# A change to a kernel

A Trainium2 kernel in raw Bass. Each change is traced through the code before it is run; then its result is given, and at the end why.

## The kernel

This version passes the check below. Parts that the changes do not touch are left out, as marked.

~~~python
from contextlib import ExitStack
import numpy as np
import concourse.bass as bass
from concourse import mybir
F32 = mybir.dt.float32
F32R = mybir.dt.float32r
BF16 = mybir.dt.bfloat16
ALU = mybir.AluOpType
ACT = mybir.ActivationFunctionType
AX = mybir.AxisListType
B, S, E = 2, 1024, 128
TOK = B * S
P = 128
H, HD = 16, 8
HQ = 4
NQUAD = H // HQ
NIT = B * NQUAD
HP = P // HQ
KB = S // P
GW = 512
NG = TOK // GW
NPART = 3
# ... lines 23 to 36 left out
class Sems:
    def __init__(self, nc, ctx):
        self.nc, self.ctx = nc, ctx
    def __call__(self, name):
        return self.ctx.enter_context(self.nc.semaphore(name))
# ... lines 42 to 44 left out
def sbuf(nc, ctx):
    return lambda name, shape, dt: ctx.enter_context(nc.sbuf_tensor(name, shape, dt))
def psum(nc, ctx):
    return lambda name, width=GW: ctx.enter_context(nc.psum_tensor(name, [P, width], F32))
# ... lines 49 to 51 left out
        sb, pb, sem = sbuf(nc, ctx), psum(nc, ctx), Sems(nc, ctx)
        Wq, Wk = sb("p0_Wq", [P, P], F32), sb("p0_Wk", [P, P], F32)
        Hs = sb("p0_Hs", [P, ROWS], F32)
        square = sb("p0_square", [P, 2, TOK], F32)
        k2 = sb("p0_k2", [P, TOK], F32)
        rest = sb("p0_rest", [P, 2, TOK], F32)
        part = sb("p0_part", [P, 2, NPART, TOK], BF16)
# ... lines 59 to 61 left out
        (loaded, proj_ready, squared, k2_done, norm_ready, part1, rest_done, part2, part3, norm_step, norm3, stored) = (
            sem(f"p0_{n}") for n in ("loaded", "proj_ready", "squared", "k2_done", "norm_ready", "part1", "rest_done",
                                     "part2", "part3", "norm_step", "norm3", "stored"))
        def grp(g):
            return slice(g * GW, (g + 1) * GW)
        with nc.Block() as block:
            @block.sync
            def _(sp):
                sp.dma_start(Wq[:], wq).then_inc(loaded, 16)
                sp.dma_start(Wk[:], wk).then_inc(loaded, 16)
                sp.dma_start(Hs[:], headsel).then_inc(loaded, 16)
                for g in range(NG):
                    for m, (dst, copies) in enumerate(((QS, NPART), (KS, NPART + 2))):
                        for i, written in enumerate((part1, part2, part3)):
                            sp.wait_ge(written, g * 2 + m + 1)
                            for at in range(i, copies, NPART):
                                sp.dma_start(dst[:, at, :, grp(g)], part[:, m, i, grp(g)]).then_inc(stored, 16)
                    sp.wait_ge(norm_step, g * 3 + 3)
                    sp.wait_ge(norm3, g + 1)
                    sp.dma_start(QN[:, :, grp(g)], npart[0:H, :, grp(g)]).then_inc(stored, 16)
                    sp.dma_start(KN[:, :, grp(g)], npart[ROWS:ROWS + H, :, grp(g)]).then_inc(stored, 16)
                sp.wait_ge(stored, NG * (NPART + NPART + 2 + 2) * 16)
# ... lines 84 to 104 left out
            def _(act):
                for g in range(NG):
                    for m, ps in enumerate((psQ, psK)):
                        act.wait_ge(proj_ready, g * 2 + m + 1)
                        nc.scalar.activation(part[:, m, 0, grp(g)], ps[g % 2][:], ACT.Copy, scale=(1.0, -2.0)[m]).then_inc(part1, 1)
                        nc.scalar.activation(square[:, m, grp(g)], ps[g % 2][:], ACT.Square).then_inc(squared, 1)
                    for m in range(2):
                        act.wait_ge(rest_done, g * 2 + m + 1)
                        nc.scalar.activation(part[:, m, 1, grp(g)], rest[:, m, grp(g)], ACT.Copy).then_inc(part2, 1)
            @block.vector
            def _(dve):
                for g in range(NG):
                    dve.wait_ge(squared, g * 2 + 1)
                    nc.vector.tensor_tensor(rest[:, 0, grp(g)], psQ[g % 2][:], part[:, 0, 0, grp(g)], ALU.subtract).then_inc(rest_done, 1)
                    dve.wait_ge(squared, g * 2 + 2)
                    nc.vector.tensor_scalar(k2[:, grp(g)], psK[g % 2][:], -2.0, None, ALU.mult).then_inc(k2_done, 1)
                    dve.wait_ge(k2_done, g + 1)
                    nc.vector.tensor_tensor(rest[:, 1, grp(g)], k2[:, grp(g)], part[:, 1, 0, grp(g)], ALU.subtract).then_inc(rest_done, 1)
                    dve.wait_ge(norm_ready, g * 2 + 2)
                    norm = psN[g % 2][0:2 * ROWS, :]
                    nc.vector.tensor_copy(npart[:, 0, grp(g)], norm).then_inc(norm_step, 1)
                    dve.wait_ge(norm_step, g * 3 + 1)
                    nc.vector.tensor_tensor(nrest[:, grp(g)], norm, npart[:, 0, grp(g)], ALU.subtract).then_inc(norm_step, 1)
                    dve.wait_ge(norm_step, g * 3 + 2)
                    nc.vector.tensor_copy(npart[:, 1, grp(g)], nrest[:, grp(g)]).then_inc(norm_step, 1)
            @block.gpsimd
            def _(pool):
                for g in range(NG):
                    for m in range(2):
                        pool.wait_ge(part2, g * 2 + m + 1)
                        nc.gpsimd.tensor_tensor(part[:, m, 2, grp(g)], rest[:, m, grp(g)], part[:, m, 1, grp(g)],
                                                ALU.subtract).then_inc(part3, 1)
                    pool.wait_ge(norm_step, g * 3 + 3)
                    nc.gpsimd.tensor_tensor(npart[:, 2, grp(g)], nrest[:, grp(g)], npart[:, 1, grp(g)], ALU.subtract).then_inc(norm3, 1)
# ... lines 139 to 146 left out
def attention_l0(nc, x_dram, wv, gamma, QS, KS, QN, KN, OC, kept, load_ahead):
    NT = len(TILES0)
    RING, LAG = 3, 2
# ... lines 150 to 152 left out
    with ExitStack() as ctx:
        sb, pb, sem = sbuf(nc, ctx), psum(nc, ctx), Sems(nc, ctx)
        QP = [sb(f"a0_QP{s}", [P, HQ, S], BF16) for s in range(2)]
        KP = [sb(f"a0_KP{s}", [P, HQ, S], BF16) for s in range(2)]
        XB = [sb(f"a0_XB{s}", [P, S], F32) for s in range(2)]
        WV = [sb(f"a0_WV{s}", [P, P], F32) for s in range(2)]
        V = [sb(f"a0_V{s}", [P, S], F32) for s in range(2)]
        PR = [sb(f"a0_PR{T}", [P, HQ, S], F32) for T in range(NT)]
        OALL = sb("a0_OALL", [P, NIT, S], F32)
        gam, ng, lo, hi = (sb(f"a0_{n}", [P, H], F32) for n in ("gam", "ng", "lo", "hi"))
        ring = [pb(f"a0_ring{r}", S) for r in range(RING)]
        OUT = pb("a0_OUT", S)
# ... lines 165 to 167 left out
        ring_filled, ring_read, clamped, masked, pv_done, out_read = (
            sem(n) for n in ("ring_filled", "ring_read", "clamped", "masked", "pv_done", "out_read"))
# ... lines 170 to 176 left out
        with nc.Block() as block:
# ... lines 178 to 181 left out
                def load(it):
                    b, q, s = it // NQUAD, it % NQUAD, it % 2
                    tok, heads = slice(b * S, (b + 1) * S), slice(q * HQ, (q + 1) * HQ)
                    got = pack_loaded[s]
                    for r in range(NPART):
                        rows = slice(r, PAIRS, NPART)
                        sp.dma_start(QP[s][rows], QS[heads, :, :, tok].rearrange("h i d t -> (i d) h t")).then_inc(got, 16)
                        sp.dma_start(KP[s][rows], KS[heads, r:r + 3, :, tok].rearrange("h i d t -> (i d) h t")).then_inc(got, 16)
                    sp.dma_start(QP[s][PAIRS:PAIRS + 3], QN[heads, :, tok].rearrange("h i t -> i h t")).then_inc(got, 16)
                    sp.dma_start(KP[s][ONES_ROW:ONES_ROW + 3], KN[heads, :, tok].rearrange("h i t -> i h t")).then_inc(got, 16)
                    sp.dma_start(XB[s][:], x_dram[:, tok]).then_inc(got, 16)
                    sp.dma_start(WV[s][:], wv[q]).then_inc(got, 16)
# ... lines 194 to 210 left out
            def _(pool):
                set_slot(pool, nc.gpsimd, 1)
                def mask(it, T, s):
                    for j in range(HQ):
                        pool.wait_ge(clamped, it * (NT * HQ) + (T * HQ + j + 1))
                        pool.nop(nofuse=True)
                        for kb, c0, n in TILES0[T]:
                            d = PR[T][:, j, c0 + n - P:c0 + n]
                            last = nc.gpsimd.affine_select(out=d, in_=d, compare_op=ALU.is_gt, fill=0.0, base=0,
                                                           pattern=[[-1, P]], channel_multiplier=1)
                        last.then_inc(masked, 1)
                with pool.Fori(0, NIT // 2) as k:
                    for s in range(2):
                        for T in range(NT):
                            mask(k * 2 + s, T, s)
            @block.tensor
            def _(pe):
# ... lines 228 to 244 left out
                def weigh(it, T, s, quarter):
# ... lines 246 to 250 left out
                    for kb, c0, w in TILES0[T]:
                        for a, b in pieces(0, w, GW // 2):
# ... lines 253 to 255 left out
                            for j in range(HQ):
                                rows = slice(j * HP, (j + 1) * HP)
                                last = nc.tensor.matmul(OUT[rows, a:b], V[s][:, kb * P + j * HP:kb * P + (j + 1) * HP],
# ... lines 259 to 287 left out
            def _(act):
                act.wait_ge(gamma_ready, 3)
                def pair(it, b_quad, s, first):
# ... lines 291 to 294 left out
                    for T in range(NT):
                        for j in range(HQ):
# ... lines 297 to 302 left out
                            nc.scalar.activation(PR[T][:, j, 0:WIDTH0[T]], ring[n % RING][:, 0:WIDTH0[T]],
                                                 ACT.Exp, scale=ng[:, head]).then_inc(ring_read, 1)
# ... lines 305 to 310 left out
            def _(dve):
                set_slot(dve, nc.vector, 0)
                dve.wait_ge(gamma_loaded, 16)
                nc.vector.tensor_scalar(ng[:], gam[:], -1.0 / float(np.sqrt(HD)), None, ALU.mult).then_inc(gamma_ready, 1)
                nc.vector.tensor_scalar(lo[:], gam[:], 0.0, None, ALU.is_lt).then_inc(gamma_ready, 1)
                dve.wait_ge(gamma_ready, 2)
                nc.vector.tensor_scalar(hi[:], lo[:], 3.0e38, 1.0, ALU.mult, ALU.add).then_inc(gamma_ready, 1)
# ... lines 318 to 324 left out
                def copy_out(it):
                    dve.wait_ge(pv_done, it * NT + NT)
                    o = OALL[:, bass.ds(it, 1), :] if not isinstance(it, int) else OALL[:, it, :]
                    nc.vector.tensor_copy(o, OUT[:]).then_inc(out_read, 1)
                def pair(it, b_quad, s, first):
                    for T in range(NT):
                        clamp(it, T, s, b_quad)
                        if T == 1 and not first:
                            copy_out(it - 1)
                pair(0, 0, 0, True)
                pair(1, 1, 1, False)
                with dve.Fori(1, NIT // 2) as k:
                    for s in range(2):
# ... lines 338 to 362 stand in the diff
            return t[:, g * GW:(g + 1) * GW]
        with nc.Block() as block:
            @block.sync
            def _(sp):
                if load_ahead is not None:
                    load_ahead(sp)
                if out is not None:
                    for g in range(NG):
                        sp.wait_ge(done, base + g + 1)
                        sp.dma_start(grp(out, g), grp(X, g)).then_inc(stored, 16)
# ... lines 373 to 437 stand in the diff
        sb, pb, sem = sbuf(nc, ctx), psum(nc, ctx), Sems(nc, ctx)
        W = sb("r0_W", [P, NE0], F32)
        bias = sb("r0_bias", [P, NE0], F32)
        tri = sb("r0_tri", [P, NGRP, NGRP], F32)
# ... lines 442 to 452 left out
        loaded, logits, scored, step, turned, copied, kept, stored = (
            sem(f"r0_{n}") for n in ("loaded", "logits", "scored", "step", "turned", "copied", "kept", "stored"))
        with nc.Block() as block:
            @block.sync
            def _(sp):
                sp.dma_start(W[:], gate_w).then_inc(loaded, 16)
                sp.dma_start(bias[:], gate_bias.partition_broadcast(P)).then_inc(loaded, 16)
                sp.dma_start(tri[:], earlier.partition_broadcast(P)).then_inc(loaded, 16)
                for g in range(NG):
                    sp.wait_ge(kept, g + 1)
                    sp.dma_start(routing[:, g * GW:(g + 1) * GW], RT[:, g * GW:(g + 1) * GW]).then_inc(stored, 16)
                sp.wait_ge(stored, 16 * NG)
            @block.tensor
            def _(pe):
                pe.wait_ge(loaded, 48)
                for t in range(NT_TOK):
                    last = nc.tensor.matmul(psL[:, t * NE0:(t + 1) * NE0], X[:, t * P:(t + 1) * P], W[:],
                                            start=True, stop=True)
                last.then_inc(logits, 1)
                pe.wait_ge(copied, 1)
                for t in range(NT_TOK):
                    last = nc.tensor.transpose(psT[t // 4][0:NE0, (t % 4) * P:(t % 4 + 1) * P], rw[:, t], consts["ident"][:])
                    if t % 4 == 3:
                        last.then_inc(turned, 1)
            @block.scalar
            def _(act):
                act.wait_ge(logits, 1)
                nc.scalar.activation(sc[:].rearrange("p t e -> p (t e)"), psL[:], ACT.Sigmoid).then_inc(scored, 1)
            @block.vector
            def _(dve):
# ... lines 483 to 527 left out
def experts_l0(nc, X, Y, routing, w_chunks):
    NW = 3
    NH = 4
# ... lines 531 to 543 left out
    with ExitStack() as ctx:
        sb, pb, sem = sbuf(nc, ctx), psum(nc, ctx), Sems(nc, ctx)
        XH, XL = sb("e0_XH", [P, TOK], F32R), sb("e0_XL", [P, TOK], F32R)
        RAW = [sb(f"e0_RAW{s}", [P, 3, P], F32) for s in range(NW)]
# ... lines 548 to 551 left out
        T = [sb(f"e0_T{s}", [P, GW], F32) for s in range(2)]
# ... lines 553 to 565 left out
        def grp(g):
            return slice(g * GW, (g + 1) * GW)
# ... lines 568 to 570 left out
                def load(c):
                    sp.dma_start(RAW[c % NW][:], w_chunks[c]).then_inc(w_loaded[c % NW], 16)
# ... lines 573 to 696 left out
def project_l1(nc, X, t, mp, late, PR, QS, KS):
    NV = 4
    with ExitStack() as ctx:
        sb, pb, sem = sbuf(nc, ctx), psum(nc, ctx), Sems(nc, ctx)
        W, DEC = t["W"], t["DEC"]
        lat, rest = PR[0:DL + 1, 2].rearrange("p j c -> p (j c)"), PR[:, 0:2].rearrange("p s w c -> p w s c")
        loaded, dec_loaded, first_stored, stored = (t[n] for n in ("loaded", "dec_loaded", "first_stored", "stored"))
        kv = sb("p1_kv", [P, TOK], F32)
        val = sb("p1_val", [P, NV, 2, GW], F32)
        early = sb("p1_early", [P, NV, NPART, S], BF16)
# ... lines 707 to 711 left out
        def grp(g):
            return slice(g * GW, (g + 1) * GW)
        def part(g, w, i):
            return (early, late)[g // 2][:, w, i, g % 2 * GW:(g % 2 + 1) * GW]
        with nc.Block() as block:
# ... lines 717 to 788 left out
            def _(dve):
                dve.wait_ge(dec_loaded, 16)
                for g in range(NG):
                    pos = slice((g % 2) * GW, (g % 2 + 1) * GW)
                    for w in range(NV + 1):
                        if w < NV:
                            if w % 2 == 0:
                                dve.wait_ge(k_ready if w else q_ready, g + 1)
                            src = (psQ if w < 2 else psK)[g % 2]
# ... lines 798 to 805 left out
            def _(pool):
                nc.gpsimd.memset(lat[DL:DL + 1, :], 1.0).then_inc(ones_set, 1)
                pool.wait_ge(ones_set, 1)
                for g in range(2):
                    for w in range(NV):
                        pool.wait_ge(part2, g * NV + w + 1)
                        nc.gpsimd.tensor_tensor(part(g, w, 2), rest[:, w, g % 2], part(g, w, 1), ALU.subtract).then_inc(part3, 1)
NHALF = 2 * NIT
NPR = 3
VC = HD + 1
VW = H * VC
# ... lines 817 to 822 left out
def ahead_l1_attention(nc, ctx, a):
    sb, sem = sbuf(nc, ctx), Sems(nc, ctx)
    return dict(
        W={n: sb(f"p1_{n}", list(a[n].shape), F32) for n in ("wq", "wk", "wv", "down", "upk")},
        WV=sb("p1_WV", [DL + 1, VW], F32), DEC=sb("p1_DEC", [P, 4, S], F32), COR=sb("a1_COR", [P, 2 * S - P], F32),
        ID=sb("a1_ID", [P, P], BF16),
        loaded=sem("p1_loaded"), dec_loaded=sem("p1_dec_loaded"), cor_loaded=sem("cor_loaded"),
        first_stored=sem("p1_first_stored"), stored=[sem(f"p1_stored{b}") for b in range(B)])
def load_ahead_l1_attention(sp, t, a):
    for n, w in t["W"].items():
        sp.dma_start(w[:], a[n]).then_inc(t["loaded"], 16)
    sp.dma_start(t["WV"][:], a["upv"]).then_inc(t["loaded"], 16)
    sp.dma_start(t["DEC"][:], a["decays"].partition_broadcast(P)).then_inc(t["dec_loaded"], 16)
    sp.dma_start(t["COR"][:], a["correct"]).then_inc(t["cor_loaded"], 16)
    sp.dma_start(t["ID"][:], a["ident16"]).then_inc(t["cor_loaded"], 16)
class MaxPacks:
    Q_LOADS, K_LOADS = 8 * 16, 12 * 16
    def __init__(self, nc, ctx, QS, KS):
        sb, sem = sbuf(nc, ctx), Sems(nc, ctx)
        self.QS, self.KS = QS, KS
        self.Q = [sb(f"a1_QM{s}", [P, 2, 2, S], BF16) for s in range(2)]
        self.K = [sb(f"a1_KM{s}", [P, 2, 2, GW], BF16) for s in range(2)]
        self.q_loaded = [sem(f"qm_loaded{s}") for s in range(2)]
        self.k_loaded = [sem(f"km_loaded{s}") for s in range(2)]
    def load_q(self, eng, it):
        b, q, s = it // NQUAD, it % NQUAD, it % 2
        for g in GROUPS:
            heads = slice(q * HQ + g // 2 * 2, q * HQ + g // 2 * 2 + 2)
            for r in range(2):
                rows = slice(g * MROWS + r, (g + 1) * MROWS, 2)
                eng.dma_start(self.Q[s][rows].rearrange("r h a t -> r (h a) t"), self.QS[heads, :, 0:2, :, b * S:(b + 1) * S].rearrange("h a i d t -> (i d) (h a) t"))\
                    .then_inc(self.q_loaded[s], 16)
    def load_k(self, eng, it):
        b, q, s = it // NQUAD, it % NQUAD, it % 2
        for g in GROUPS:
            heads = slice(q * HQ + g // 2 * 2, q * HQ + g // 2 * 2 + 2)
            tok = slice(b * S + g % 2 * GW, b * S + (g % 2 + 1) * GW)
            r0 = g * MROWS
            eng.dma_start(self.K[s][r0:r0 + MROWS:2].rearrange("r h a t -> r (h a) t"), self.KS[heads, :, 0:2, :, tok].rearrange("h a i d t -> (i d) (h a) t"))\
                .then_inc(self.k_loaded[s], 16)
# ... lines 863 to 869 stand in the diff
    NTILE = HQ * KB // 2
    NMAX = NHALF * NTILE
    LEAD = NTILE + 6
    NGROUP = NHALF * NT
# ... lines 874 to 876 left out
    FILL = GW // VW
    NFILL = -(-B * KB // FILL)
# ... lines 879 to 885 left out
    def tile_slot(m):
        return m + sum(tiles_until_turn(h) <= m for h in range(NHALF))
# ... lines 888 to 902 left out
    with ExitStack() as ctx:
        sb, pb, sem = sbuf(nc, ctx), psum(nc, ctx), Sems(nc, ctx)
        QP = [sb(f"a1_QP{s}", [PAIRS + 2, 2, HQ, 2, GW], BF16) for s in range(2)]
        KP = [sb(f"a1_KP{s}", [PAIRS + 2, HQ, 2, S], BF16) for s in range(2)]
        COR, ID, WV, stored = (t[n] for n in ("COR", "ID", "WV", "stored"))
        V = sb("a1_V", [P, B * KB, VW], F32)
        lat, rest = PR[0:DL + 1, 2].rearrange("p j c -> p (j c)"), PR[:, 0:2].rearrange("p s w c -> p w s c")
        junk = sb("a1_junk", [P, 2, S], BF16)
        OST = [sb(f"a1_OST{s}", [P, GW], F32) for s in range(2)]
        SPREAD = sb("a1_SPREAD", [P, 2, GW], F32)
        SUM, INV = ([sb(f"a1_{n}{s}", [HQ * HD, SC], F32) for s in range(2)] for n in ("SUM", "INV"))
# ... lines 914 to 922 stand in the diff
            "out_stored", "out_fetched", "inverse_stored", "inverse_spread"))
        ones_loaded, out_clear, s_filled, s_read, m_filled, m_read, masked, pv_done, out_read, neg_done, m_rows, inverse_done, scaled, mid_done, low_done, v_ready, v_kept = (
            sem(n) for n in ("ones_loaded", "out_clear", "s_filled", "s_read", "m_filled", "m_read", "masked", "pv_done", "out_read",
                             "neg_done", "m_rows", "inverse_done", "scaled", "mid_done", "low_done", "v_ready", "v_kept"))
        def load_pack_q(eng, it):
            b, q, s = it // NQUAD, it % NQUAD, it % 2
# ... lines 929 to 945 left out
        with nc.Block() as block:
            @block.sync
            def _(sp):
                def max_rows(h):
                    s = h // 2 % 2
                    sp.wait_ge(m_read, turn_slots[h] + 1)
                    for i in range(2):
                        sp.dma_start(QP[s][PAIRS + i:PAIRS + i + 1, h % 2].rearrange("p j a t -> p (j a t)"), MT[:, i, :]).then_inc(m_rows, 16)
                def store(h):
                    sp.wait_ge(out_read, h + 1)
# ... lines 956 to 969 left out
                def spread_inverse(h):
                    rows, tok = out_place(h)
                    sp.wait_ge(inverse_stored[h % 2], (h // 2 + 1) * 16)
                    sp.dma_start(SPREAD[rows, h % 2], RD[h].unsqueeze(1).to_broadcast([HQ, HD, GW])).then_inc(inverse_spread[h % 2], 16)
# ... lines 974 to 1043 left out
            def _(pe):
# ... lines 1045 to 1047 left out
                def max_tile(m):
# ... lines 1049 to 1056 left out
                    for var in (1, 0):
                        for half in range(2):
                            a, b = (half * GW, min(cut, (half + 1) * GW)) if var else (max(cut, half * GW), (half + 1) * GW)
                            if a < b:
                                rows = slice((2 * (j // 2) + half) * MROWS, (2 * (j // 2) + half + 1) * MROWS)
                                last = nc.tensor.matmul(mring[k % 2][:, a:b], mp.Q[s][rows, j % 2, var, row * P:(row + 1) * P],
                                                        mp.K[s][rows, j % 2, var, a - half * GW:b - half * GW], start=True, stop=True)
                    last.then_inc(m_filled, 1)
                def turn(h):
# ... lines 1066 to 1068 left out
                    for part in range(2):
                        last = nc.tensor.transpose(mring[k % 2][0:2 * NTILE, part * GW:part * GW + P // 2].bitcast(BF16),
# ... lines 1071 to 1078 left out
                def scores(g, j):
# ... lines 1080 to 1087 left out
                    for a, b, kb, var in segments(T, h % 2):
                        last = nc.tensor.matmul(ring[n % NRING][:, a - h % 2 * GW:b - h % 2 * GW],
# ... lines 1090 to 1093 left out
                def weigh(g):
# ... lines 1095 to 1102 left out
                    for a, b, kb, var in segments(T, h % 2):
                        a, b = a - h % 2 * GW, b - h % 2 * GW
                        for j in range(HQ):
                            v0 = (q * HQ + j) * VC
                            last = nc.tensor.matmul(OUT[j * HP:j * HP + VC, a:b], V[:, b0 + kb, v0:v0 + VC],
                                                    PR[:, g % NPR, j, a:b], start=(T == 0), stop=(T == NT - 1), skip_group_check=True)
                    last.then_inc(pv_done, 1)
                def values(f):
                    if f >= NRING:
                        pe.wait_ge(v_kept, f - NRING + 1)
                    for n in range(f * FILL, min(f * FILL + FILL, B * KB)):
                        last = nc.tensor.matmul(ring[f % NRING][:, n % FILL * VW:(n % FILL + 1) * VW], lat[:, n * P:(n + 1) * P], WV[:],
                                                start=True, stop=True)
                    last.then_inc(v_ready, 1)
# ... lines 1117 to 1133 left out
                for g in range(NGROUP + LAG):
                    if g < NGROUP:
                        for j in range(HQ - 1):
                            scores(g, j)
                        maxima(g)
# ... lines 1139 to 1144 stand in the diff
                    act.wait_ge(pv_done, (h + 1) * NT)
                    if h >= 2:
                        act.wait_ge(out_stored[h % 2], h // 2 * 16)
                    nc.scalar.activation(OST[h % 2][:], OUT[:], ACT.Copy).then_inc(out_read, 1)
                def keep_values(f):
                    n = min(FILL, B * KB - f * FILL)
                    act.wait_ge(v_ready, f + 1)
                    nc.scalar.activation(V[:, f * FILL:f * FILL + n].rearrange("p n c -> p (n c)"), ring[f % NRING][:, 0:n * VW], ACT.Copy).then_inc(v_kept, 1)
                for n in range(8):
                    w, half = n % 4, n // 4
                    nc.scalar.activation(late[:, w, 1, half * GW:(half + 1) * GW], rest[:, w, half], ACT.Copy).then_inc(mid_done, 1)
# ... lines 1156 to 1158 left out
                for g in range(NGROUP):
                    for j in range(HQ):
                        n = g * HQ + j
                        act.wait_ge(s_filled, n + 1)
                        if j == 0 and g >= NPR:
                            act.wait_ge(pv_done, g - NPR + 1)
                        nc.scalar.activation(PR[:, g % NPR, j, :], ring[n % NRING][:], ACT.Exp).then_inc(s_read, 1)
# ... lines 1166 to 1171 stand in the diff
                    h, i, k = m // NTILE, m % NTILE, tile_slot(m)
                    row, at = h % 2 * 4 + i // HQ, MAX_ORDER[i % HQ] * 4 + i // HQ
                    dve.wait_ge(m_filled, k + 1)
                    c = S - P - row * P
                    nc.vector.tensor_tensor_reduce(out=junk[:, i % 2, :], in0=mring[k % 2][:], in1=COR[:, c:c + S], scale=1.0,
                                                   scalar=-3.0e38, op0=ALU.mult, op1=ALU.max,
                                                   accum_out=top[h % 2][:, at:at + 1]).then_inc(m_read, 1)
                def negate(h):
                    dve.wait_ge(m_read, tile_slot((h + 1) * NTILE - 1) + 1)
                    tops = top[h % 2][:].rearrange("p (j r) -> p j r", j=HQ)
                    high, low = (neg_part[:, i, :].rearrange("p (j a r) -> p j a r", j=HQ, a=2) for i in range(2))
                    nc.vector.tensor_scalar(high, tops.unsqueeze(2).to_broadcast([P, HQ, 2, NTILE // HQ]), -1.0, None, ALU.mult).then_inc(neg_done, 1)
                    dve.wait_ge(neg_done, 3 * h + 1)
                    for a in range(2):
                        nc.vector.scalar_tensor_tensor(low[:, :, a], tops, -1.0, high[:, :, a], ALU.mult, ALU.subtract).then_inc(neg_done, 1)
                def keep_rows(h):
# ... lines 1188 to 1192 left out
                    nc.vector.tensor_copy(MT[:], turned).then_inc(m_read, 1)
                def invert(h):
                    dve.wait_ge(out_fetched[h % 2], (h // 2 + 1) * 32)
                    nc.vector.reciprocal(INV[h % 2][:], SUM[h % 2][:]).then_inc(inverse_done, 1)
                def scale(h):
# ... lines 1198 to 1230 left out
def ahead_l1(nc, ctx):
    sb, sem = sbuf(nc, ctx), Sems(nc, ctx)
    return dict(
        W=sb("r1_W", [P, NE1], F32), tri=sb("r1_tri", [P, NE1, NE1], F32),
        RAW=[sb(f"e1_RAW{s}", [P, 2, HID], F32) for s in range(2)],
        BF=sb("e1_BF", [P, NX1 * CH1], F32), BP=sb("e1_BP", [P, NX1], F32),
        route_loaded=sem("r1_loaded"), bias_loaded=sem("bias_loaded"), w_loaded=[sem(f"w_loaded{s}") for s in range(2)])
def load_ahead_l1(sp, t, a):
    sp.dma_start(t["W"][:], a["wr"]).then_inc(t["route_loaded"], 16)
    sp.dma_start(t["tri"][:], a["earlier"].partition_broadcast(P)).then_inc(t["route_loaded"], 16)
    for e in range(2):
        sp.dma_start(t["RAW"][e][:], a["w_experts"][e]).then_inc(t["w_loaded"][e], 16)
    sp.dma_start(t["BF"][:], a["bias_fc"]).then_inc(t["bias_loaded"], 16)
    sp.dma_start(t["BP"][:], a["bias_proj"]).then_inc(t["bias_loaded"], 16)
def experts_l1(nc, X, Y, t, consts, gates_dram, w_experts):
# ... lines 1246 to 1248 left out
    NF, NH, ND = 3, 4, 4
    TURN_AT = 28
    LATE = 31
    with ExitStack() as ctx:
        sb, pb, sem = sbuf(nc, ctx), psum(nc, ctx), Sems(nc, ctx)
        W, tri, RAW, BF, BP = (t[n] for n in ("W", "tri", "RAW", "BF", "BP"))
# ... lines 1255 to 1277 left out
        def grp(g):
            return slice(g * GW, (g + 1) * GW)
# ... lines 1280 to 1283 left out
        with nc.Block() as block:
# ... lines 1285 to 1305 left out
            def _(pool):
                for e in range(NX1):
                    s = e % 2
                    pool.wait_ge(w_loaded[s], (e // 2 + 1) * 16)
                    if e >= 2:
                        pool.wait_ge(down_done, (e - 1) * SE)
                    nc.gpsimd.tensor_copy(WH[s][:], RAW[s][:]).then_inc(w_split[s], 1)
                    pool.wait_ge(w_split[s], (e // 2) * 5 + 1)
                    for k in range(2):
                        for c in range(0, HID, 2 * P):
                            nc.gpsimd.tensor_tensor(WL[s][:, k, c:c + 2 * P], RAW[s][:, k, c:c + 2 * P],
                                                    WH[s][:, k, c:c + 2 * P].bitcast(F32), ALU.subtract).then_inc(w_split[s], 1)
# ... lines 1318 to 1346 left out
                        last = nc.tensor.matmul(psR[g * G1:(g + 1) * G1, (m % 4) * P:(m % 4 + 1) * P], gates[:, m], consts["ident"][:],
                                                start=True, stop=True)
# ... lines 1349 to 1386 left out
            def _(dve):
# ... lines 1388 to 1415 left out
                def add(u):
# ... lines 1417 to 1455 left out
                v.tensor_tensor(gates[:, :, 0:NE1], pr[:], wide(sm[:]), ALU.mult).then_inc(copied, 1)
# ... lines 1457 to 1474 left out
def build(nc, a, out):
    q0 = nc.dram_tensor("q0_parts", (H, NPART, HD, TOK), BF16).ap()
    k0 = nc.dram_tensor("k0_parts", (H, NPART + 2, HD, TOK), BF16).ap()
    qn0 = nc.dram_tensor("q0_norm_parts", (H, NPART, TOK), BF16).ap()
    kn0 = nc.dram_tensor("k0_norm_parts", (H, NPART, TOK), BF16).ap()
    row = TOK + 2 * P
    q1 = nc.dram_tensor("q1_parts", (H, 2, NPART, HD, row), BF16).ap()
    k1 = nc.dram_tensor("k1_parts", (H, 2, NPART, HD, row), BF16).ap()
    o1 = nc.dram_tensor("o1_sums", (NHALF, P, GW), F32).ap()
    r1 = nc.dram_tensor("o1_inverse", (NHALF, HQ, GW), F32).ap()
    gates1 = nc.dram_tensor("gates1", (NE1, TOK), F32).ap()
    routing0 = nc.dram_tensor("routing0", (NE0, TOK), F32).ap()
# ... lines 1487 to 1512 stand in the diff
            Y = sbuf(nc, part)("Y_m0", [P, TOK], F32)
            route_l0(nc, X, a["gate_w"], a["gate_bias"], a["earlier"], consts, routing0)
# ... lines 1515 to 1536 stand in the diff
    from concourse.bass_utils import run_bass_kernel_spmd
    w = {n: np.asarray(v) for n, v in inputs.items()}
    def by_quad(m):
        o = np.zeros((NQUAD, m.shape[0], HQ, HP), m.dtype)
        o[..., :HD] = m.reshape(m.shape[0], NQUAD, HQ, HD).transpose(1, 0, 2, 3)
        return o.reshape(NQUAD, m.shape[0], P)
    def with_sums(m):
        o = np.zeros((DL + 1, H, VC), m.dtype)
# ... lines 1545 to 1555 left out
    first = np.concatenate([w["L1_ffn_Wfc_s"][None], w["L1_ffn_Wfc"]])
    second = np.concatenate([w["L1_ffn_Wproj_s"][None], w["L1_ffn_Wproj"]])
    second = second.reshape(NE1 + 1, CH1, P, P).transpose(0, 2, 1, 3).reshape(NE1 + 1, P, HID)
    bias_fc = np.concatenate([w["L1_ffn_bfc_s"][None], w["L1_ffn_bfc"]]).reshape(-1, P).T
    bias_proj = np.concatenate([w["L1_ffn_bproj_s"][None], w["L1_ffn_bproj"]]).T
    pos = DECAY * (np.arange(S) - S // 2)
    scale = E ** -0.5
    decays = np.stack([scale * np.exp(pos), scale * np.exp(-pos), np.exp(-pos), np.exp(pos)])
    correct = np.ones((P, 2 * S - P))
    row, col = np.arange(P)[:, None], np.arange(P)[None, :]
    correct[:, S - P:S] = np.exp(-2 * DECAY * np.maximum(col - row, 0))
# ... lines 1567 to 1583 stand in the diff
    arrays = {f"in_{n}": np.ascontiguousarray(v) for n, v in arrays.items()}
    nc = bacc.Bacc("TRN2", target_bir_lowering=False, num_devices=1)
    aps = {n[3:]: nc.dram_tensor(n, v.shape, mybir.dt.from_np(v.dtype), kind="ExternalInput").ap() for n, v in arrays.items()}
    out = nc.dram_tensor("out_xT", (P, TOK), F32, kind="ExternalOutput").ap()
    build(nc, aps, out)
    r = run_bass_kernel_spmd(nc, [arrays], core_ids=[0])
    return r.results[0]["out_xT"].T.reshape(B, S, E)
~~~

## The check

Each version is built for the chip and then run in the instruction-level simulator with its race detector on. The run must end, and the outputs must be finite and agree with the reference within bounds. A version can fail by a data race, a semaphore race, a deadlock, NaN or inf, wrong values, a read of memory that it has not written, or a refusal by the build. The simulator fills memory that was never written with NaN and refuses most reads of bytes that still belong to an earlier tile.

## Change 1, to the kernel above

~~~diff
--- before.py
+++ after.py
@@ -338,25 +338,23 @@
                         pair(k * 2 + s, (k % 2) * 2 + s, s, False)
                 copy_out(NIT - 1)
 def norm_signals(sem):
-    return {n: sem(f"norm_{n}") for n in ("mean", "centred", "squared", "variance", "dev", "inv", "spread", "done",
-                                          "delta", "y_ready")}
-def add_and_norm(nc, name, X, Y, consts, signals, turn, W=None, OC=None, ready=None, out=None, load_ahead=None):
-    mean_of = consts["mean_of"]
+    return {n: sem(f"norm_{n}") for n in ("centred", "squared", "variance", "kept", "dev", "inv", "spread", "done")}
+def normalise(nc, name, X, consts, signals, turn, Y=None, update=None, C=None, out=None, load_ahead=None):
     TG = GW // P
     with ExitStack() as ctx:
         sb, pb, sem = sbuf(nc, ctx), psum(nc, ctx), Sems(nc, ctx)
         base = turn * NG
-        C = [sb(f"{name}_C{g}", [P, GW], F32) for g in range(NG)]
         Q = [sb(f"{name}_Q{g}", [P, GW], F32) for g in range(NG)]
+        CS = [sb(f"{name}_CS{g}", [P, GW], F32) for g in range(NG)]
         dev_of = sb(f"{name}_dev_of", [P, NG, TG], F32)
         inv_of = sb(f"{name}_inv_of", [P, NG, TG], F32)
-        first = [pb(f"{name}_mean{g}") for g in range(NG)]
+        warm = sb(f"{name}_warm", [P, 1], F32)
+        begun = C is not None
+        if not begun:
+            C = [pb(f"{name}_C{g}") for g in range(NG)]
         scale = [pb(f"{name}_scale{g}") for g in range(NG)]
-        mean, centred, squared, variance, dev, inv, spread, done = (
-            signals[n] for n in ("mean", "centred", "squared", "variance", "dev", "inv", "spread", "done"))
-        if W is not None:
-            delta, y_ready = (signals[n] for n in ("delta", "y_ready"))
-            with_terms = turn // 2
+        centred, squared, variance, kept, dev, inv, spread, done = (
+            signals[n] for n in ("centred", "squared", "variance", "kept", "dev", "inv", "spread", "done"))
         if out is not None:
             stored = sem(f"{name}_stored")
         def grp(t, g):
@@ -373,65 +371,82 @@
                     sp.wait_ge(stored, 16 * NG)
             @block.tensor
             def _(pe):
+                def variance_of(g):
+                    pe.wait_ge(squared, base + g + 1)
+                    for t in range(TG):
+                        last = nc.tensor.matmul(scale[g][:, t:t + 1], Q[g][:, t * P:(t + 1) * P], consts["mean_of"][:],
+                                                start=True, stop=True)
+                    last.then_inc(variance, 1)
                 def spread_inverse(g):
                     pe.wait_ge(inv, base + g + 1)
                     for t in range(TG):
                         last = nc.tensor.matmul(scale[g][:, t * P:(t + 1) * P], inv_of[:, g, t:t + 1].to_broadcast([P, P]),
                                                 consts["ident"][:], start=True, stop=True)
                     last.then_inc(spread, 1)
-                if W is not None:
+                if update is None:
                     for g in range(NG):
-                        for arrived, count in ready(g):
+                        nc.tensor.matmul(C[g][:], consts["centre"][:], grp(Y, g), start=True, stop=True).then_inc(centred, 1)
+                else:
+                    if not begun:
+                        update.centre_weights(pe, scale[NG - 1])
+                        for g in range(NG):
+                            nc.tensor.matmul(C[g][:], consts["centre"][:], grp(X, g), start=True, stop=False, skip_group_check=True)
+                    pe.wait_ge(update.weights_kept, 1)
+                    for g in range(NG):
+                        for arrived, count in update.ready(g):
                             pe.wait_ge(arrived, count)
-                        nc.tensor.matmul(first[g][:], W[:], grp(OC, g), start=True, stop=True).then_inc(delta, 1)
-                for g in range(NG):
-                    if W is not None:
-                        pe.wait_ge(y_ready, with_terms * NG + g + 1)
-                    nc.tensor.matmul(first[g][:], mean_of[:], grp(Y, g), start=True, stop=True).then_inc(mean, 1)
-                for g in range(NG):
-                    pe.wait_ge(squared, base + g + 1)
-                    for t in range(TG):
-                        last = nc.tensor.matmul(scale[g][:, t:t + 1], Q[g][:, t * P:(t + 1) * P], mean_of[:, 0:1],
-                                                start=True, stop=True)
-                    last.then_inc(variance, 1)
-                    if g:
-                        spread_inverse(g - 1)
+                        nc.tensor.matmul(C[g][:], update.centred_weights[:], grp(update.OC, g), start=False, stop=True,
+                                         skip_group_check=True).then_inc(centred, 1)
+                variance_of(0)
+                for g in range(1, NG):
+                    variance_of(g)
+                    spread_inverse(g - 1)
                 spread_inverse(NG - 1)
+            @block.scalar
+            def _(act):
+                nc.scalar.activation(warm[:], consts["eps"][:], ACT.Sqrt)
+                if update is not None and not begun:
+                    update.keep_weights(act, scale[NG - 1])
+                for g in range(NG):
+                    act.wait_ge(centred, base + g + 1)
+                    nc.scalar.activation(Q[g][:], C[g][:], ACT.Square).then_inc(squared, 1)
+                for g in range(NG):
+                    act.wait_ge(variance, base + g + 1)
+                    nc.scalar.activation(dev_of[:, g], scale[g][:, 0:TG], ACT.Sqrt, bias=consts["eps"][:]).then_inc(dev, 1)
             @block.vector
             def _(dve):
-                if W is not None:
-                    for g in range(NG):
-                        dve.wait_ge(delta, with_terms * NG + g + 1)
-                        nc.vector.tensor_tensor(grp(Y, g), grp(X, g), first[g][:], ALU.add).then_inc(y_ready, 1)
-                    dve.wait_ge(y_ready, (with_terms + 1) * NG)
-                def centre(g):
-                    dve.wait_ge(mean, base + g + 1)
-                    nc.vector.tensor_tensor(C[g][:], grp(Y, g), first[g][:], ALU.subtract).then_inc(centred, 1)
                 def invert(g):
                     dve.wait_ge(dev, base + g + 1)
                     nc.vector.reciprocal(inv_of[:, g], dev_of[:, g]).then_inc(inv, 1)
-                centre(0)
-                centre(1)
-                for g in range(NG):
+                def rescale(g):
+                    dve.wait_ge(spread, base + g + 1)
+                    dve.wait_ge(kept, base + g + 1)
+                    nc.vector.tensor_tensor(grp(X, g), CS[g][:], scale[g][:], ALU.mult).then_inc(done, 1)
+                for g in range(NG):
+                    dve.wait_ge(squared, base + g + 1)
+                    nc.vector.tensor_copy(CS[g][:], C[g][:]).then_inc(kept, 1)
+                invert(0)
+                for g in range(1, NG):
                     invert(g)
-                    if g + 2 < NG:
-                        centre(g + 2)
-                    dve.wait_ge(spread, base + g + 1)
-                    nc.vector.tensor_tensor(grp(X, g), C[g][:], scale[g][:], ALU.mult).then_inc(done, 1)
+                    rescale(g - 1)
+                rescale(NG - 1)
                 dve.wait_ge(done, base + NG)
-            @block.scalar
-            def _(act):
-                def square(g):
-                    act.wait_ge(centred, base + g + 1)
-                    nc.scalar.activation(Q[g][:], C[g][:], ACT.Square).then_inc(squared, 1)
-                square(0)
-                for g in range(NG):
-                    if g + 1 < NG and g < 1:
-                        square(g + 1)
-                    act.wait_ge(variance, base + g + 1)
-                    nc.scalar.activation(dev_of[:, g], scale[g][:, 0:TG], ACT.Sqrt, bias=consts["eps"][:]).then_inc(dev, 1)
-                    if g + 2 < NG:
-                        square(g + 2)
+class OutputProduct:
+    def __init__(self, nc, ctx, name, consts, OC, ready):
+        sb, sem = sbuf(nc, ctx), Sems(nc, ctx)
+        self.nc, self.consts, self.OC, self.ready = nc, consts, OC, ready
+        self.turned_weights = sb(f"WOT{name}", [P, P], F32)
+        self.centred_weights = sb(f"WOC{name}", [P, P], F32)
+        self.loaded, self.weights_centred, self.weights_kept = (sem(f"wo{name}_{n}") for n in ("loaded", "centred", "kept"))
+    def load(self, sp, src):
+        sp.dma_start(self.turned_weights[:], src).then_inc(self.loaded, 16)
+    def centre_weights(self, pe, bank):
+        pe.wait_ge(self.loaded, 16)
+        self.nc.tensor.matmul(bank[:, 0:P], self.turned_weights[:], self.consts["centre"][:], start=True, stop=True)\
+            .then_inc(self.weights_centred, 1)
+    def keep_weights(self, act, bank):
+        act.wait_ge(self.weights_centred, 1)
+        self.nc.scalar.activation(self.centred_weights[:], bank[:, 0:P], ACT.Copy).then_inc(self.weights_kept, 1)
 NT_TOK = TOK // P
 def route_l0(nc, X, gate_w, gate_bias, earlier, consts, routing):
     with ExitStack() as ctx:
@@ -863,7 +878,7 @@
             for i in range(2):
                 eng.dma_start(self.K[s][r0 + 1 + i * 2 * HD:r0 + (i + 1) * 2 * HD:2].rearrange("r h a t -> r (h a) t"), self.KS[heads, :, 1 - i, :, tok].rearrange("h a d t -> d (h a) t"))\
                     .then_inc(self.k_loaded[s], 16)
-def attention_l1(nc, t, mp, late, PR, ones16, QS, KS, OD, RD, OC):
+def attention_l1(nc, t, mp, late, PR, ones16, QS, KS, OD, RD, OC, X, consts, C, output):
     NT = KB + 1
     LAG = 2
     NRING = 3
@@ -914,9 +929,9 @@
         top = [sb(f"a1_top{s}", [P, NTILE], F32) for s in range(2)]
         neg_part = sb("a1_neg_part", [P, 2, 2 * NTILE], BF16)
         MT = sb("a1_MT", [2 * NTILE, 2, P], BF16)
-        ring = [pb(f"a1_ring{r}") for r in range(NRING)]
+        ring = C[0:NRING]
         mring = [pb(f"a1_mring{r}", S) for r in range(2)]
-        OUT = pb("a1_OUT")
+        OUT = C[NRING]
         pack_loaded = [sem(f"pack_loaded{s}") for s in range(2)]
         cor_loaded = t["cor_loaded"]
         out_stored, out_fetched, inverse_stored, inverse_spread = ([sem(f"{n}{half}") for half in range(2)] for n in (
@@ -1139,6 +1154,15 @@
                         scores(g, HQ - 1)
                     if g >= LAG:
                         weigh(g - LAG)
+                pe.wait_ge(m_read, tile_slot(NMAX - 1) + 2)
+                output.centre_weights(pe, mring[0])
+                pe.wait_ge(s_read, NGROUP * HQ)
+                for g in range(NG):
+                    if g == NRING:
+                        pe.wait_ge(out_read, NHALF)
+                    nc.tensor.matmul(C[g][:], consts["centre"][:], X[:, g * GW:(g + 1) * GW], start=True, stop=False, skip_group_check=True)
+                for _ in range(30):
+                    nc.tensor.matmul(mring[1][:, 0:GW], ID[:], ID[:].unsqueeze(1).to_broadcast([P, GW // P, P]), start=True, stop=True)
             @block.scalar
             def _(act):
                 def copy_out(h):
@@ -1166,6 +1190,7 @@
                     if g % NT == LAG - 1 and g >= NT:
                         copy_out(g // NT - 1)
                 copy_out(NHALF - 1)
+                output.keep_weights(act, mring[0])
             @block.vector
             def _(dve):
                 def take_max(m):
@@ -1487,26 +1512,27 @@
     with ExitStack() as ctx:
         sb = sbuf(nc, ctx)
         X = sb("X", [P, TOK], F32)
-        mean_of, ident = sb("mean_of", [P, P], F32), sb("ident", [P, P], F32)
+        mean_of, ident, centre = sb("mean_of", [P, 1], F32), sb("ident", [P, P], F32), sb("centre", [P, P], F32)
         eps = sb("eps", [P, 1], F32)
-        consts = dict(mean_of=mean_of, ident=ident, eps=eps)
+        consts = dict(mean_of=mean_of, ident=ident, centre=centre, eps=eps)
         loaded = Sems(nc, ctx)("x_loaded")
         signals = norm_signals(Sems(nc, ctx))
         with nc.Block() as block:
             @block.sync
             def _(sp):
-                for tile, src in ((X, a["xT"]), (mean_of, a["mean_of"]), (ident, a["ident"]), (eps, a["eps"])):
+                for tile, src in ((X, a["xT"]), (mean_of, a["mean_of"]), (ident, a["ident"]), (centre, a["centre"]), (eps, a["eps"])):
                     sp.dma_start(tile[:], src).then_inc(loaded, 16)
-                sp.wait_ge(loaded, 64)
+                sp.wait_ge(loaded, 80)
         project_l0(nc, X, a["wq0"], a["wk0"], a["head_sum"], q0, k0, qn0, kn0)
         with ExitStack() as part:
-            OC, WO = sbuf(nc, part)("OC0", [P, TOK], F32), sbuf(nc, part)("WO0", [P, P], F32)
-            wo_loaded, kept = Sems(nc, part)("wo0_loaded"), [Sems(nc, part)(f"out0_kept{b}") for b in range(B)]
+            OC = sbuf(nc, part)("OC0", [P, TOK], F32)
+            kept = [Sems(nc, part)(f"out0_kept{b}") for b in range(B)]
+            output0 = OutputProduct(nc, part, "0", consts, OC, lambda g: ((kept[g // 2], NQUAD * HQ * 16),))
             attention_l0(nc, a["xT"], a["wv0"], a["gamma"], q0, k0, qn0, kn0, OC, kept,
-                         lambda sp: sp.dma_start(WO[:], a["wo0"]).then_inc(wo_loaded, 16))
-            Y = sbuf(nc, part)("Y_a0", [P, TOK], F32)
-            add_and_norm(nc, "n0a", X, Y, consts, signals, 0, WO, OC, lambda g: ((wo_loaded, 16), (kept[g // 2], NQUAD * HQ * 16)))
-        OC1, WO1, wo1_loaded = sb("OC1", [P, TOK], F32), sb("WO1", [P, P], F32), Sems(nc, ctx)("wo1_loaded")
+                         lambda sp: output0.load(sp, a["wo0"]))
+            normalise(nc, "n0a", X, consts, signals, 0, update=output0)
+        OC1 = sb("OC1", [P, TOK], F32)
+        output1 = OutputProduct(nc, ctx, "1", consts, OC1, lambda g: ())
         attention = ExitStack()
         consts1 = ahead_l1_attention(nc, attention, a)
         with ExitStack() as part:
@@ -1515,22 +1541,22 @@
             experts_l0(nc, X, Y, routing0, a["w_chunks"])
             def load_ahead(sp):
                 load_ahead_l1_attention(sp, consts1, a)
-                sp.dma_start(WO1[:], a["wo1"]).then_inc(wo1_loaded, 16)
-            add_and_norm(nc, "n0m", X, Y, consts, signals, 1, load_ahead=load_ahead)
+                output1.load(sp, a["wo1"])
+            normalise(nc, "n0m", X, consts, signals, 1, Y=Y, load_ahead=load_ahead)
         with ExitStack() as moe:
+            banks = ExitStack()
             with attention as part:
                 packs = MaxPacks(nc, part, q1, k1)
                 late, PR = sbuf(nc, part)("p1_late", [P, 4, NPART, S], BF16), sbuf(nc, part)("a1_PR", [P, NPR, HQ, GW], F32)
                 project_l1(nc, X, consts1, packs, late, PR, q1, k1)
-                attention_l1(nc, consts1, packs, late, PR, a["ones16"], q1, k1, o1, r1, OC1)
+                C1 = [psum(nc, banks)(f"n1a_C{g}") for g in range(NG)]
+                attention_l1(nc, consts1, packs, late, PR, a["ones16"], q1, k1, o1, r1, OC1, X, consts, C1, output1)
             early = ahead_l1(nc, moe)
-            with ExitStack() as part:
-                Y = sbuf(nc, part)("Y_a1", [P, TOK], F32)
-                add_and_norm(nc, "n1a", X, Y, consts, signals, 2, WO1, OC1, lambda g: ((wo1_loaded, 16),),
-                             load_ahead=lambda sp: load_ahead_l1(sp, early, a))
+            with banks:
+                normalise(nc, "n1a", X, consts, signals, 2, update=output1, C=C1, load_ahead=lambda sp: load_ahead_l1(sp, early, a))
             Y = sbuf(nc, moe)("Y_m1", [P, TOK], F32)
             experts_l1(nc, X, Y, early, consts, gates1, a["w_experts"])
-            add_and_norm(nc, "n1m", X, Y, consts, signals, 3, out=out)
+            normalise(nc, "n1m", X, consts, signals, 3, Y=Y, out=out)
 def kernel(**inputs):
     import concourse.bacc as bacc
     import ml_dtypes
@@ -1567,17 +1593,18 @@
     arrays = {
         "xT": w["L0_attn_q"].reshape(TOK, E).T,
         "wq0": w["L0_attn_Wq"], "wk0": w["L0_attn_Wk"], "wv0": by_quad(w["L0_attn_Wv"]),
-        "wo0": w["L0_attn_Wo"], "gamma": w["L0_attn_gamma"],
+        "wo0": w["L0_attn_Wo"].T, "gamma": w["L0_attn_gamma"],
         "head_sum": np.repeat(np.eye(H, 32), HD, 0).astype(np.float32),
         "gate_w": w["L0_ffn_gate_w"].T, "gate_bias": w["L0_ffn_gate_bias"],
         "earlier": np.tril(np.ones((NGRP, NGRP)), -1).astype(np.float32),
         "w_chunks": np.stack([gate, up, down], 2),
         "wq": w["L1_attn_W_q"], "wk": w["L1_attn_W_k"], "wv": w["L1_attn_W_v"], "down": w["L1_attn_W_down_kv"],
         "upk": w["L1_attn_W_up_k"], "upv": with_sums(w["L1_attn_W_up_v"]),
-        "wo1": w["L1_attn_W_o"], "decays": decays.astype(np.float32),
+        "wo1": w["L1_attn_W_o"].T, "decays": decays.astype(np.float32),
         "correct": correct.astype(np.float32), "ident16": np.eye(P).astype(ml_dtypes.bfloat16),
         "ones16": np.ones((2, 2 * HQ * S), ml_dtypes.bfloat16),
-        "ident": np.eye(P).astype(np.float32), "mean_of": np.full((P, P), 1 / E, np.float32),
+        "ident": np.eye(P).astype(np.float32), "mean_of": np.full((P, 1), 1 / E, np.float32),
+        "centre": (np.eye(P) - 1 / E).astype(np.float32),
         "eps": np.full((P, 1), EPS, np.float32), "wr": w["L1_ffn_Wr"],
         "w_experts": np.stack([first, second], 2), "bias_fc": bias_fc, "bias_proj": bias_proj,
     }
~~~

### Trace

1. Hunks in order.
- `norm_signals` drops `mean`, `delta`, `y_ready` and adds `kept`. `normalise` replaces `add_and_norm`. C moves from SBUF to four PSUM banks (or is passed in). CS and `warm` are new in SBUF, and `scale` keeps four banks.
- PE, ACT and DVE programs are rewritten. `OutputProduct` is new, with two [P,P] tiles and three semaphores.
- `attention_l1`: `ring = C[0:3]`, `OUT = C[3]`. PE gains a tail (weight centring, four X matmuls, 30 matmuls into `mring[1]`) and ACT gains `keep_weights`.
- `build`: `centre` is loaded, `mean_of` is [P,1], the count is 80, Y_a0/Y_a1 are gone, and a `banks` stack holds C1.
- Host: `wo0`, `wo1` transposed, `centre` added.

2. Does the algebra hold? The first product is `lhsT.T @ rhs` with lhsT = Wo.T and rhs = centre, so it gives Wo·centre. The second adds (Wo·centre).T·OC = centre·Wo.T·OC. The old path formed Wo.T·OC, added X and subtracted the mean. Centre is I − 1/E and symmetric, so centre·X + centre·Wo.T·OC is the same value. The variance uses Q against `mean_of[:]` with [P,1], formerly `mean_of[:, 0:1]`. Values match to rounding.

3. First block: five loads of 16 give 80, and the wait is 80. `warm` reads `eps`, written there, and nobody reads `warm`.

4. Turn 0, base 0. PE waits `loaded` 16, raised by `output0.load` through `load_ahead` in attention_l0. The call site inside that function is left out, but the same hook carried the old WO load. PE writes `scale[3][:, 0:128]` and raises `weights_centred` to 1; ACT reads it and raises `weights_kept`. Meanwhile PE writes C[0..3], which are other banks. PE then waits `weights_kept` 1 before anything else, so `variance_of(3)` cannot meet ACT's read of scale[3].

5. Accumulation. C[g] gets `start=True, stop=False`, then `start=False, stop=True`. Between them PE writes only other banks. The Trainium skill (PSUM page) says a start matmul clears bits of its own 2 KiB bank only, so C[g]'s bits stay set and the second matmul adds. `centred` rises once per g to 4.

6. Consumers. ACT waits `centred` g+1 and squares C[g]. DVE waits `squared` g+1 and copies C[g] to CS[g]. Both read bank C[g], but in order through `squared`. At g=1 ACT may square C[1] while DVE copies C[0]: separate banks. Four copies raise `kept` to 4.

7. `scale[g]`: PE writes columns 0:4, `variance` lets ACT read, `dev` lets DVE invert, and `inv` lets PE rewrite the bank for the spread; `spread` lets DVE read. For g=0, PE may be writing variance in scale[1] while ACT reads scale[0]. For g=3 PE runs `variance_of(3)`, `spread_inverse(2)`, `spread_inverse(3)`, each with its own wait. `rescale` reads CS (SBUF) and scale (PSUM): one PSUM tensor input, legal on VectorE. It waits `kept`, which closes the same-engine read-after-write.

8. Cycle? ACT does all squares before any dev. DVE does all copies before `invert(0)`. PE's `variance_of(1)` needs `squared` 2, which needs no DVE step. No circular wait. In turns 1, 2 and 3 every shared signal has risen exactly four per turn, so bases 4, 8 and 12 match.

9. X overwritten too early? DVE writes X[g] after `spread`; PE's reads of X precede `centred` on PE. In n0m and n1m the operand is Y, formerly used for the mean directly. The dropped `y_ready` wait guarded only a DVE add that is gone.

10. attention_l1 tail, mring[0]. PE waits `m_read >= tile_slot(NMAX-1) + 2`. NHALF is 16, NTILE 16, NMAX 256. With the last turn after the last tile, tile_slot(255) = 255 + 15 = 270, and the wait is 272 = 256 + 16, every DVE read of mring. `tiles_until_turn` is left out, so the position of the last turn is not printed; a turn of h needs all maxima of h, which supports 15. All mring reads are then complete, so writing mring[0] and mring[1] is free.

11. ring banks: `s_read >= NGROUP*HQ` is every Exp read, which also follows the earlier value copies with their own `v_kept`. C[3] is OUT: at g==3 PE waits `out_read >= NHALF`, that is 16, the last `copy_out`. ACT performs that copy before `keep_weights`, and its `pv_done` comes from `weigh`, already issued. No deadlock.

12. ACT reads mring[0] while the 30 matmuls write `mring[1][:, 0:GW]`; each mring is two banks, so the banks differ. Operand sizes: ID is [P,128] bf16, the broadcast is 4×128 = 512 columns, fp32 output one bank. Both operands are bf16.

13. Do the 30 matmuls race the reuse of ID's bytes? They carry no increment, the attention stack closes after the block, and `load_ahead_l1` DMAs into new tiles from the sync queue. Order rests on the end of `nc.Block()`. If that end drains PE, ID's last read is complete. Its body is not printed; nothing printed shows it lets matmuls run past it. This stays the riskiest place. The X matmuls there are covered by PE order and `centred`.

14. Next block, `begun`: PE waits `weights_kept` 1 before touching scale, which reuses the mring banks, so ACT's read is over. C1 is still allocated in `banks`. PSUM: C1 4 + mring 4 = 8 banks, then C1 4 + scale 4 = 8. Project_l1 runs before C1 exists. PSUM allocation stays nested.

15. SBUF in attention_l1, bytes per partition. X, OC1, constants and two weights: 18,440. COR, DEC, WV, ID: 24,896, with five W near 2,200. QM/KM 24,576; late and PR 49,152; QP/KP 65,536; V 9,216; junk, OST, SPREAD 12,288; top, neg_part, MT 1,024. Sum near 207,300, plus SUM/INV. If SC is 64 (2,048 values over 32 partitions) those are 1,024, giving about 208,350 against about 212,800. Growth is about 1 KiB. W widths and SC are left out, so the total is not exact, but no excess is shown. The norm turns lose 8 KiB of Y_a0/Y_a1.

16. Weighing: values, counts, banks and accumulation all close. What remains are the block-end ordering of the 30 ID reads and the SBUF margin, neither shown to fail. The riskiest new access is the X matmul into OUT's bank, closed by `pe.wait_ge(out_read, NHALF)`. The forecast is a pass.

Verdict before the run: it passes the check (chance of passing: 80 in 100).

### Result

The version passed the check. It also gave the right result on a Trainium2 chip.

## Why change 1 passed

A near version failed with a data race:

~~~text
PsumBankConflict: PSUM bank conflict (core 0): Activation READ(n0a_C0) and the earlier DVE READ(n0a_C0) both use PSUM bank 0, partitions 0-31, and nothing orders them: the earlier instruction is DVE instruction #200 and engine Activation is only synchronized with DVE instructions through #199.
Prior Instruction I-2732 : DVE TensorCopy wait:S[norm_centred]>=1 out=[dt.float32@n0a_CS0_set:[[512, 128], [1, 512]]] in=[dt.float32@n0a_C0_set:[[512, 128], [1, 512]]]  update:S[norm_kept]++1
[cut]
~~~

From that version to this one:

~~~diff
--- before.py
+++ after.py
@@ -424,5 +424,5 @@
                     nc.vector.tensor_tensor(grp(X, g), CS[g][:], scale[g][:], ALU.mult).then_inc(done, 1)
                 for g in range(NG):
-                    dve.wait_ge(centred, base + g + 1)
+                    dve.wait_ge(squared, base + g + 1)
                     nc.vector.tensor_copy(CS[g][:], C[g][:]).then_inc(kept, 1)
                 invert(0)
~~~

The easiest place to break was the new double read of a PSUM bank. Before this change `C[g]` lay in SBUF, so no such pair existed. Now `C = [pb(f"{name}_C{g}") for g in range(NG)]` puts it in PSUM. ACT reads it in `nc.scalar.activation(Q[g][:], C[g][:], ACT.Square).then_inc(squared, 1)` and DVE reads it in `nc.vector.tensor_copy(CS[g][:], C[g][:]).then_inc(kept, 1)`.

The deciding rule is on the Trainium skill's PSUM page and in the message: two engines may not use one bank and quadrant at once, reads included. `dve.wait_ge(squared, base + g + 1)` closes it, because `squared` rises only when the Square of that group is complete.

The near version waited on `centred` there, the same increment that releases ACT. Its message names the DVE TensorCopy with `wait:S[norm_centred]>=1` and an Activation read of `n0a_C0`, and says nothing orders them. The Activation instruction is cut off; it is likely the Square.

While DVE copies group g, ACT can square group g+1, which is another bank.

The trace in hindsight. The forecast was right. Step 6 decided it: both engines read `C[g]`, "but in order through `squared`", which is what the near run shows to be needed.

Step 15 has two false numbers. "top, neg_part, MT 1,024" is 128 + 128 + 512 = 768 bytes. "Growth is about 1 KiB" is 516 bytes in attention_l1: 4 for `mean_of`, 512 for `centre` and 1,024 for two weights, less 1,024 for the old `mean_of` and `WO1`.

Step 10 (`tiles_until_turn`), step 13 (block end) and step 15 (`SC`, W widths) rested on left-out lines or a guess. The result shows that the build found space and that no race or hang was reported.

To carry over. When a change moves a tile from SBUF to PSUM, list every engine that reads it and check that two readers of one bank and quadrant are ordered with each other, not merely each after the producer.
